# Group-normalised residual block with a dynamic, attention-weighted 1x1 convolution

A Trainium2 kernel in raw Bass, and a series of changes to it. Each change is traced through the code, then its result is given.

The kernel handles two images a turn, with the first and last turns written out and the middle turns in a hardware loop on the sync, scalar, vector and tensor engines. The sync engine streams `x` into the 14 slots of `xs`. The vector engine takes statistics, forms the attentions and mixes four weight sets, while ScalarE normalises chunks and writes the float16 high parts of values, from which the vector engine forms the low parts. The tensor engine multiplies the parts into seven PSUM banks, ScalarE evacuates them into `y`, and the vector engine adds `y` onto the residual in the ring. GpSimd prepares the batch-norm constants and adds the first image's residual by accumulating DMAs. All ordering across engines is by hand-placed semaphores.

## The inputs

The reference program's inputs, by name, type and shape:

~~~text
x: float32 [32, 512, 56, 56]
L0_conv_fc_w: float32 [32, 512]
L0_conv_abn_g: float32 [32]
L0_conv_abn_b: float32 [32]
L0_conv_abn_m: float32 [32]
L0_conv_abn_v: float32 [32]
L0_conv_ch_w: float32 [512, 32]
L0_conv_ch_b: float32 [512]
L0_conv_fl_w: float32 [512, 32]
L0_conv_fl_b: float32 [512]
L0_conv_kn_w: float32 [4, 32]
L0_conv_kn_b: float32 [4]
L0_conv_weight: float32 [4, 512, 512]
L0_conv_bn_g: float32 [512]
L0_conv_bn_b: float32 [512]
L0_conv_bn_m: float32 [512]
L0_conv_bn_v: float32 [512]
~~~

## The kernel

This version passes the check below. Parts that the changes do not touch are left out, as marked.

~~~python
import concourse.bass as bass
from concourse import mybir
from contextlib import ExitStack
P = 128
GROUP = 16
HIDDEN = 32
KERNELS = 4
CHUNKS = 7
RING = 2 * CHUNKS
BANKS = 7
HEAD_PADDING = 12
X_SCALE = 256.0
W_TOP = 2.0 ** 15
GN_EPS = 1e-5
BN_EPS = 1e-5
def columns(ct):
    sizes = [("fc", ct * HIDDEN), ("bn_v", ct), ("abn_v", HIDDEN), ("abn_g", HIDDEN), ("abn_b", HIDDEN),
             ("abn_m", HIDDEN), ("bn_g", ct), ("bn_b", ct), ("bn_m", ct),
             ("heads", (2 * ct + KERNELS) * (HIDDEN + 1)), ("ident", P)]
    at, where = 0, {}
    for name, n in sizes:
        where[name] = (at, at + n)
        at += n
    return where, at
class Turn:
    def __init__(self, engine, i):
        self.engine, self.i, self.known = engine, i, {}
    def at(self, per_turn, c):
        if isinstance(self.i, int):
            return self.i * per_turn + c
        if per_turn not in self.known:
            self.known[per_turn] = self.engine.snap(self.i * per_turn)
        return self.known[per_turn] + c
def build(nc, x, wt, par, out):
    f32, f16 = mybir.dt.float32, mybir.dt.float16
    ALU, ACT, AX = mybir.AluOpType, mybir.ActivationFunctionType, mybir.AxisListType
    B, C, HW = x.shape
    CT = C // P
    COLS = HW // CHUNKS
    TURNS = B // 2
    HEADS = 2 * CT + KERNELS
    where, n_par = columns(CT)
    x_d = x.rearrange("b (t p) n -> b p t n", p=P)
    out_d = out.rearrange("b (t p) n -> b p t n", p=P)
    ctx = ExitStack()
    with ctx:
        def sb(name, shape, dt=f32):
            return ctx.enter_context(nc.sbuf_tensor(name, shape, dt))
        def sem(name):
            return ctx.enter_context(nc.semaphore(name))
        xs = sb("x_ring", [P, 2, CT, HW])
        xn = sb("x_norm", [P, 2, CT, COLS])
        xhi = sb("x_hi", [P, 2, CT, COLS], f16)
        xlo = sb("x_lo", [P, 2, CT, COLS], f16)
        y = sb("y", [P, 2, CT, COLS])
        w = sb("weight", [P, CT, KERNELS, CT, P])
        mix = sb("mixed_weight", [P, CT, CT, P])
        whi = sb("w_hi", [P, 2, CT, CT, P], f16)
        wlo = sb("w_lo", [P, 2, CT, CT, P], f16)
        pa = sb("params", [P, n_par])
        ones = sb("ones", [P, P])
        bst = sb("chunk_stats", [P, 2, CT, CHUNKS, 6])
        SQ = 32
        mv = sb("mean_var", [P, SQ // 2, 2])
        turned = sb("turned_mean_var", [P, SQ])
        group_sum = sb("group_sums", [P, 2, SQ // GROUP])
        back = sb("group_mean_rows", [P, 2, SQ // GROUP, GROUP])
        away = sb("turned_deviation", [P, SQ])
        spread = sb("turned_spread", [P, SQ])
        grouped = sb("group_mean_var", [P, 2, SQ // 2, 2])
        gm = sb("group_mean", [P, CT])
        dev = sb("mean_deviation", [P, CT])
        ve = sb("var_eps", [P, CT])
        ln = sb("ln_var", [P, CT])
        r0 = sb("rstd_guess", [P, CT])
        tmp = sb("newton", [P, CT])
        rstd = sb("rstd", [P, CT])
        nscale = sb("norm_scale", [P, 2, CT])
        nbias = sb("norm_bias", [P, 2, CT])
        pooled = sb("pooled", [P, CT])
        fcp = sb("fc_pooled", [P, CT, HIDDEN])
        padding = sb("padding", [P, HEAD_PADDING])
        fcs = sb("fc_sums", [P, HIDDEN])
        hid = sb("hidden", [P, HIDDEN + 1])
        prod = sb("head_products", [P, HEADS, HIDDEN + 1])
        fca = sb("fc_scaled", [P, CT, HIDDEN])
        hbias = sb("hidden_bias", [P, HIDDEN])
        z = sb("logits", [P, HEADS])
        kmax = sb("kernel_max", [P, 1])
        ez = sb("exp_logits", [P, HEADS])
        sig = sb("sigmoids", [P, 2 * CT])
        ksum = sb("kernel_sum", [P, 1])
        katt = sb("kernel_att", [P, KERNELS])
        catt = sb("channel_att_scaled", [P, CT])
        oscale = sb("out_scale", [P, 2, CT])
        V36 = CT + HIDDEN
        v_all = sb("bn_vars", [P, V36])
        ln_all = sb("bn_ln", [P, V36])
        r_all = sb("bn_guess", [P, V36])
        t_all = sb("bn_newton", [P, V36])
        rs_all = sb("bn_rstd", [P, V36])
        inv = sb("bn_scale", [P, CT])
        arow = sb("abn_scale", [P, HIDDEN])
        obias = sb("out_bias", [P, CT])
        wsum = sb("weight_abs_sums", [P, CT])
        wsum1 = sb("weight_abs_sum", [P, 1])
        wtop = sb("weight_top", [1, 1])
        wall = sb("weight_top_all", [P, 1])
        wscale = sb("weight_scale", [P, 1])
        acc = [ctx.enter_context(nc.psum_tensor(f"product_{k}", [P, 512], f32)) for k in range(BANKS)]
        small = ctx.enter_context(nc.psum_tensor("small", [P, 512], f32))
        hid_p = small[:, 256:256 + HIDDEN]
        top_row, top_all = small[0:1, 64:64 + P], small[:, 200:201]
        BLOCK_W = KERNELS * CT * P
        xn_free = xn[:, :, :, :].rearrange("p a t n -> p (a t n)")[:, 0:BLOCK_W]
        xhi0 = whi[:, 1].rearrange("p o t c -> p (o t c)")[:, 0:CT * COLS].rearrange("p (t n) -> p t n", t=CT)
        xlo0 = wlo[:, 1].rearrange("p o t c -> p (o t c)")[:, 0:CT * COLS].rearrange("p (t n) -> p t n", t=CT)
        xn0 = y[:, 1]
        awake = ones[:, :].bitcast(f16)
        def by_block(tile):
            return tile[:, :, :, :].rearrange("p o t c -> p o (t c)")
        def p_(name):
            return pa[:, where[name][0]:where[name][1]]
        def ring(slot):
            u, n = divmod(slot, CHUNKS)
            return xs[:, u, :, n * COLS:(n + 1) * COLS]
        params_in = sem("params_in")
        heads_in = sem("heads_in")
        weight_in = [sem(f"weight_in_{o}") for o in range(CT)]
        piece_in = [sem(f"piece_in_{j}") for j in range(4 * CT)]
        tile_stats = sem("tile_stats")
        chunk_in = [sem(f"chunk_in_{k}") for k in range(RING)]
        chunk_out = [sem(f"chunk_out_{k}") for k in range(RING)]
        order = sem("vector_order")
        stats_done = sem("stats_done")
        wsum_ready = sem("wsum_ready")
        catt_ready = sem("catt_ready")
        oscale_ready = sem("oscale_ready")
        first_w_ready = sem("first_w_ready")
        wtop_ready = sem("wtop_ready")
        const_ready = sem("const_ready")
        means_ready = sem("means_ready")
        mv_clear = sem("mv_clear")
        var_ready = sem("var_ready")
        norm_ready = sem("norm_ready")
        pooled_ready = sem("pooled_ready")
        logits_ready = sem("logits_ready")
        att_ready = sem("att_ready")
        mix_ready = sem("mix_ready")
        first_mix_ready = sem("first_mix_ready")
        wlo_ready = sem("wlo_ready")
        lo_ready = sem("lo_ready")
        add_done = sem("add_done")
        ln_ready = sem("ln_ready")
        guess_ready = sem("guess_ready")
        exp_ready = sem("exp_ready")
        mix0_ready = sem("mix0_ready")
        whi_ready = sem("whi_ready")
        abs_done = sem("abs_done")
        first_whi_ready = sem("first_whi_ready")
        xn_ready = sem("xn_ready")
        first_xn_ready = sem("first_xn_ready")
        hi_ready = sem("hi_ready")
        evac_done = sem("evac_done")
        bn_order = sem("bn_order")
        bn_vars_ready = sem("bn_vars_ready")
        bn_guess_ready = sem("bn_guess_ready")
        bn_ready = sem("bn_ready")
        fca_ready = sem("fca_ready")
        xn0_ready = sem("xn0_ready")
        first_hi_ready = sem("first_hi_ready")
        first_mix0_ready = sem("first_mix0_ready")
        residual_in = sem("residual_in")
        tail_biased = sem("tail_biased")
        tail_done = [sem(f"tail_done_{t}") for t in range(CT)]
        tail_out = [sem(f"tail_out_{t}") for t in range(CT)]
        mm_done = sem("mm_done")
        top_moved = sem("top_moved")
        hid_done = sem("hid_done")
        block = ctx.enter_context(nc.Block())
        NORM_AHEAD, SPLIT_AHEAD = 2, 1
        EARLY_ADDS = CHUNKS
        PIECES = [(0, 0, 1), (0, 1, 3), (0, 3, 5), (0, 5, 7), (1, 0, 2), (1, 2, 4), (1, 4, 6), (1, 6, 7),
                  (2, 0, 1), (2, 1, 3), (2, 3, 5), (2, 5, 7), (3, 0, 2), (3, 2, 4), (3, 4, 6), (3, 6, 7)]
        @block.sync
        def _(sp):
            def load(b, slot):
                n = slot % CHUNKS
                sp.dma_start(ring(slot), x_d[b, :, :, n * COLS:(n + 1) * COLS]).then_inc(chunk_in[slot], 16)
            small_end = where["bn_m"][1]
            for j, (t, n, end) in enumerate(PIECES):
                if j == 12:
                    sp.dma_start(pa[:, 0:small_end], par[:, 0:small_end]).then_inc(params_in, 16)
                cols = slice(n * COLS, end * COLS)
                sp.dma_start(xs[:, 0, t, cols], x_d[0, :, t, cols]).then_inc(piece_in[j], 16)
            sp.dma_start(pa[:, small_end:], par[:, small_end:]).then_inc(heads_in, 16)
            for o in range(CT):
                sp.dma_start(w[:, o], wt[:, o]).then_inc(weight_in[o], 16)
            for slot in range(CHUNKS, RING):
                load(1, slot)
            def refill(s):
                if s < 2:
                    sp.wait_ge(first_hi_ready, CT * (s + 1))
                if s == 0:
                    sp.wait_ge(xn0_ready, CT)
                elif s == 1:
                    sp.wait_ge(first_xn_ready, 1)
                else:
                    sp.wait_ge(xn_ready, s + 1)
                load(2, s)
            def product_alone(s):
                sp.wait_ge(evac_done, BANKS + CT * (s + 1))
                sp.dma_start(out_d[0, :, :, s * COLS:(s + 1) * COLS], y[:, s % 2]).then_inc(chunk_out[s], 16)
            def first_half():
                refill(0)
                refill(1)
                refill(2)
                product_alone(0)
                product_alone(1)
                for s in range(3, CHUNKS):
                    refill(s)
                    product_alone(s - 1)
                product_alone(CHUNKS - 1)
            def body(i, last, first=False):
                turn = Turn(sp, i)
                if first:
                    first_half()
                for s in range(EARLY_ADDS if first else 0, RING - 1 if last else RING):
                    n = s % CHUNKS
                    b = 2 * i + s // CHUNKS
                    sp.wait_ge(add_done, turn.at(2 * RING, 4 + 2 * (s + 1)))
                    sp.dma_start(out_d[b, :, :, n * COLS:(n + 1) * COLS], ring(s)).then_inc(chunk_out[s], 16)
                    if not last:
                        sp.wait_ge(chunk_out[s], turn.at(16, 16))
                        load(b + 2, s)
            body(0, False, True)
            with sp.Fori(1, TURNS - 1) as i:
                body(i, False)
            body(TURNS - 1, True)
            for t in range(CT):
                sp.wait_ge(tail_done[t], 1)
                sp.dma_start(out_d[B - 1, :, t, (CHUNKS - 1) * COLS:], ring(RING - 1)[:, t]).then_inc(tail_out[t], 16)
            for s in range(RING):
                sp.wait_ge(chunk_out[s], 16 * (TURNS if s < RING - 1 else TURNS - 1))
            for t in range(CT):
                sp.wait_ge(tail_out[t], 16)
        @block.scalar
        def _(act):
            def norm(turn, f, t, fresh=False):
                u = f // CHUNKS % 2
                if t == 0:
                    act.wait_ge(norm_ready, turn.at(2, f // CHUNKS + 1))
                    if not fresh:
                        act.wait_ge(lo_ready, turn.at(RING, f - 1))
                ins = nc.scalar.activation(xn[:, f % 2, t], ring(f % RING)[:, t], ACT.Identity,
                                           bias=nbias[:, u, t:t + 1], scale=nscale[:, u, t:t + 1])
                if t == CT - 1:
                    ins.then_inc(xn_ready, 1)
            def split(turn, f):
                act.wait_ge(xn_ready, turn.at(RING, f + 1))
                nc.scalar.activation(xhi[:, f % 2], xn[:, f % 2], ACT.Copy).then_inc(hi_ready, 1)
            def evacuate(turn, s, t, first):
                k = 4 * s + t
                u = s // CHUNKS
                act.wait_ge(mm_done, turn.at(4 * RING, k + 1))
                if first and s < 2 + EARLY_ADDS:
                    if s >= 2 and t == 0:
                        act.wait_ge(chunk_out[s - 2], 16)
                elif t % 2 == 0:
                    act.wait_ge(add_done, turn.at(2 * RING, 2 * s + t // 2 + 1))
                nc.scalar.activation(y[:, s % 2, t], acc[k % BANKS][:, 0:COLS], ACT.Identity,
                                     bias=obias[:, t:t + 1], scale=oscale[:, u, t:t + 1]).then_inc(evac_done, 1)
            def guess(turn, b):
                act.wait_ge(var_ready, turn.at(2, b + 1))
                nc.scalar.activation(ln[:, :], ve[:, :], ACT.Ln).then_inc(ln_ready, 1)
                act.wait_ge(ln_ready, turn.at(2, b + 2))
                nc.scalar.activation(r0[:, :], ln[:, :], ACT.Exp, scale=-0.5).then_inc(guess_ready, 1)
            def exponentials(turn, b):
                act.wait_ge(logits_ready, turn.at(2, b + 1))
                nc.scalar.activation(ez[:, :], z[:, :], ACT.Exp, scale=-1.0).then_inc(exp_ready, 1)
            def first_mix(turn, b):
                act.wait_ge(att_ready, turn.at(2, b + 1))
                if b or not isinstance(turn.i, int):
                    act.wait_ge(wlo_ready, turn.at(2, b))
                nc.scalar.activation(by_block(mix), w[:, :, 0].rearrange("p o t c -> p o (t c)"), ACT.Copy,
                                     scale=katt[:, 0:1]).then_inc(mix0_ready, 1)
            def split_weight(turn, b):
                act.wait_ge(mix_ready, turn.at(2, b))
                for t in range(CT):
                    nc.scalar.activation(whi[:, b % 2, :, t], mix[:, :, t], ACT.Copy,
                                         scale=catt[:, t:t + 1]).then_inc(whi_ready, 1)
            def top(o):
                act.wait_ge(weight_in[o], 16)
                if o:
                    act.wait_ge(abs_done, o)
                nc.scalar.activation(xn_free, w[:, o].rearrange("p k t c -> p (k t c)"), ACT.Abs,
                                     accum_out=wsum[:, o:o + 1]).then_inc(abs_done, 1)
            def first_hi(s, t):
                if s == 0 and t == 0:
                    act.wait_ge(norm_ready, 1)
                nc.scalar.activation(xhi0[:, t] if s == 0 else xhi[:, 1, t], ring(s)[:, t], ACT.Identity,
                                     bias=nbias[:, 0, t:t + 1], scale=nscale[:, 0, t:t + 1]).then_inc(first_hi_ready, 1)
            def mix_first(o):
                if o == 2:
                    act.wait_ge(att_ready, 1)
                nc.scalar.activation(mix[:, o], w[:, o, 0], ACT.Copy,
                                     scale=katt[:, 0:1]).then_inc(first_mix0_ready, 1)
            def weight_hi(o):
                if o == 0:
                    act.wait_ge(catt_ready, 1)
                act.wait_ge(first_mix_ready, o + 1)
                for t in range(CT):
                    nc.scalar.activation(whi[:, 0, o, t], mix[:, o, t], ACT.Copy,
                                         scale=catt[:, t:t + 1]).then_inc(first_whi_ready, 1)
# ... lines 315 to 381 left out
        def _(dve):
            done = [0]
            def step(ins):
                done[0] += 1
                ins.then_inc(order, 1)
            def after(turn, younger=0):
                dve.wait_ge(order, turn.at(2 * STEPS, done[0] - younger))
            STEPS = 28 + CT
            def stats(turn, f, t):
                if t == 0:
                    loads_before = f // RING + (1 if f % RING >= CHUNKS else 0)
                    dve.wait_ge(chunk_in[f % RING], turn.at(16, 16 * loads_before))
                ins = nc.vector.bn_stats(bst[:, f // CHUNKS % 2, t, f % CHUNKS], ring(f % RING)[:, t])
                if t == CT - 1:
                    ins.then_inc(stats_done, 1)
# ... lines 397 to 416 left out
            def split(turn, f):
                dve.wait_ge(hi_ready, turn.at(RING, f + 1))
                nc.vector.tensor_tensor(xlo[:, f % 2], xn[:, f % 2], xhi[:, f % 2], ALU.subtract).then_inc(lo_ready, 1)
            def add(turn, s, half):
                dve.wait_ge(evac_done, turn.at(4 * RING, BANKS + 4 * s + 2 * half + 2))
                two = slice(2 * half, 2 * half + 2)
                nc.vector.tensor_tensor(ring(s)[:, two], ring(s)[:, two], y[:, s % 2, two], ALU.add).then_inc(add_done, 1)
            def newton(turn, r, guess_, v, t):
                step(nc.vector.tensor_tensor(t, guess_, guess_, ALU.mult))
                after(turn)
                step(nc.vector.tensor_tensor(t, t, v, ALU.mult))
                after(turn)
                step(nc.vector.tensor_scalar(t, t, -0.5, 1.5, ALU.mult, ALU.add))
                after(turn)
                step(nc.vector.tensor_tensor(r, guess_, t, ALU.mult))
                after(turn)
            def stats_complete(turn, b):
                dve.wait_ge(stats_done, turn.at(RING, CHUNKS * (b + 1)))
            def channel_means(turn, b):
                for t in range(CT):
                    ins = nc.vector.bn_aggr(mv[:, t], bst[:, b % 2, t].rearrange("p c k -> p (c k)"))
                ins.then_inc(means_ready, 1)
            def halves(tile):
                return tile.rearrange("p (g c) -> p g c", c=GROUP)
            def group_mean(turn, b):
                dve.wait_ge(means_ready, turn.at(2, b + 1))
                step(nc.vector.transpose(turned[:, :], mv[:, :, :].rearrange("p t k -> p (t k)")))
                after(turn)
                step(nc.vector.reduce_sum(group_sum[:, 0], halves(turned[:, :]), AX.X))
                after(turn)
                step(nc.vector.tensor_scalar(back[:, 0], group_sum[:, 0].unsqueeze(2).to_broadcast([P, SQ // GROUP, GROUP]),
                                             1.0 / GROUP, None, ALU.mult))
                after(turn)
            def group_var(turn, b):
# ... lines 451 to 462 left out
                nc.vector.scalar_tensor_tensor(out=ve[:, :], in0=grouped[:, 0, 0:CT, 1], scalar=GN_EPS,
                                               in1=grouped[:, 1, 0:CT, 0], op0=ALU.add,
                                               op1=ALU.add).then_inc(var_ready, 1)
                step(nc.vector.tensor_tensor(dev[:, :], mv[:, 0:CT, 0], grouped[:, 0, 0:CT, 0], ALU.subtract))
                step(nc.vector.tensor_copy(gm[:, :], grouped[:, 0, 0:CT, 0]))
            def norms(turn, b):
# ... lines 469 to 474 left out
                step(nc.vector.tensor_tensor(fcp[:, :, :], fca[:, :, :],
                                             pooled[:, :].unsqueeze(2).to_broadcast([P, CT, HIDDEN]), ALU.mult))
                after(turn)
                nc.vector.tensor_reduce(fcs[:, :], fcp[:, :, :].rearrange("p t a -> p a t"), AX.X,
                                        ALU.add).then_inc(pooled_ready, 1)
                nc.vector.scalar_tensor_tensor(out=nbias[:, u], in0=gm[:, :], scalar=-1.0, in1=nscale[:, u],
                                               op0=ALU.mult, op1=ALU.mult).then_inc(norm_ready, 1)
            def logits(turn, b):
                dve.wait_ge(hid_done, turn.at(2, b + 1))
                step(nc.vector.tensor_tensor(hid[:, 0:HIDDEN], hid_p, hbias[:, :], ALU.add))
                after(turn)
                step(nc.vector.scalar_tensor_tensor(out=prod[:, :, :],
                                                    in0=hid[:, :].unsqueeze(1).to_broadcast([P, HEADS, HIDDEN + 1]),
                                                    scalar=0.0, in1=p_("heads").rearrange("p (j a) -> p j a", a=HIDDEN + 1),
                                                    op0=ALU.max, op1=ALU.mult))
                after(turn)
                step(nc.vector.tensor_reduce(z[:, :], prod[:, :, :], AX.X, ALU.add))
                after(turn)
                step(nc.vector.reduce_max(kmax[:, :], z[:, 2 * CT:HEADS], AX.X))
                after(turn)
                nc.vector.tensor_scalar(z[:, 2 * CT:HEADS], z[:, 2 * CT:HEADS], kmax[:, 0:1], -1.0,
                                        ALU.subtract, ALU.mult).then_inc(logits_ready, 1)
            def attentions(turn, b):
                dve.wait_ge(exp_ready, turn.at(2, b + 1))
                step(nc.vector.reduce_sum(ksum[:, :], ez[:, 2 * CT:HEADS], AX.X))
                step(nc.vector.tensor_scalar(sig[:, :], ez[:, 0:2 * CT], 1.0, None, ALU.add))
                after(turn, 1)
                step(nc.vector.reciprocal(ksum[:, :], ksum[:, :]))
                after(turn, 1)
                step(nc.vector.reciprocal(sig[:, :], sig[:, :]))
                after(turn, 1)
                nc.vector.tensor_scalar(katt[:, :], ez[:, 2 * CT:HEADS], ksum[:, 0:1], None,
                                        ALU.mult).then_inc(att_ready, 1)
            def scaled_attentions(turn, b):
                after(turn)
                step(nc.vector.tensor_tensor(oscale[:, b % 2], sig[:, CT:2 * CT], inv[:, :], ALU.mult))
                return nc.vector.tensor_scalar(catt[:, :], sig[:, 0:CT], wscale[:, 0:1], None, ALU.mult)
            def mix_kernel(turn, b, k):
# ... lines 513 to 517 left out
                ins = nc.vector.scalar_tensor_tensor(out=by_block(mix), in0=w[:, :, k].rearrange("p o t c -> p o (t c)"),
                                                     scalar=katt[:, k:k + 1], in1=by_block(mix),
                                                     op0=ALU.mult, op1=ALU.add)
                if k == KERNELS - 1:
                    ins.then_inc(mix_ready, 1)
                else:
                    step(ins)
            def split_weight(turn, b, t):
                if t == 0:
                    dve.wait_ge(mix_ready, turn.at(2, b))
                dve.wait_ge(whi_ready, turn.at(2 * CT, CT * b + t + 1))
                ins = nc.vector.scalar_tensor_tensor(out=wlo[:, b % 2, :, t], in0=mix[:, :, t], scalar=catt[:, t:t + 1],
                                                     in1=whi[:, b % 2, :, t], op0=ALU.mult, op1=ALU.subtract)
                if t == CT - 1:
                    ins.then_inc(wlo_ready, 1)
                else:
                    step(ins)
            start = Turn(dve, 0)
            dve.sem_inc(add_done, 4 + 2 * EARLY_ADDS)
            for k in range(HEAD_PADDING):
                nc.vector.memset(padding[:, k:k + 1], 0.0)
            nc.vector.memset(mv[:, :, :], 0.0).then_inc(mv_clear, 1)
            nc.vector.memset(hid[:, HIDDEN:HIDDEN + 1], 1.0).then_inc(mv_clear, 1)
            nc.vector.memset(ones[:, :], 1.0).then_inc(const_ready, 1)
            for j in range(len(PIECES)):
                piece_stats(j)
            group_mean(start, 0)
            group_var(start, 0)
            dve.wait_ge(fca_ready, 1)
            norms(start, 0)
            def add_kernel(o, k):
                if k == 1 and o > 1:
                    dve.wait_ge(first_mix0_ready, o - 1)
                else:
                    after(start)
                ins = nc.vector.scalar_tensor_tensor(out=mix[:, o], in0=w[:, o, k], scalar=katt[:, k:k + 1],
                                                     in1=mix[:, o], op0=ALU.mult, op1=ALU.add)
                if k == KERNELS - 1:
                    ins.then_inc(first_mix_ready, 1)
                else:
                    step(ins)
            def first_split(o):
                dve.wait_ge(first_mix_ready, o + 1)
                for t in range(CT):
                    dve.wait_ge(first_whi_ready, CT * o + t + 1)
                    nc.vector.scalar_tensor_tensor(out=wlo[:, 0, o, t], in0=mix[:, o, t], scalar=catt[:, t:t + 1],
                                                   in1=whi[:, 0, o, t],
                                                   op0=ALU.mult, op1=ALU.subtract).then_inc(first_w_ready, 1)
            def first_norm(t):
                if t == 0:
                    dve.wait_ge(norm_ready, 1)
                nc.vector.tensor_scalar(xn0[:, t], ring(0)[:, t], nscale[:, 0, t:t + 1], nbias[:, 0, t:t + 1],
                                        ALU.mult, ALU.add).then_inc(xn0_ready, 1)
            dve.wait_ge(bn_ready, 1)
            dve.wait_ge(heads_in, 16)
            first_norm(0)
            logits(start, 0)
            attentions(start, 0)
            dve.wait_ge(att_ready, 1)
            for o in (0, 1):
                dve.wait_ge(weight_in[o], 16)
                step(nc.vector.tensor_scalar(mix[:, o], w[:, o, 0], katt[:, 0:1], None, ALU.mult))
                if o == 0:
                    for k in range(1, KERNELS):
                        add_kernel(0, k)
            dve.wait_ge(abs_done, CT)
            nc.vector.reduce_sum(wsum1[:, :], wsum[:, :], AX.X).then_inc(wsum_ready, 1)
            add_kernel(1, 1)
            dve.wait_ge(top_moved, 1)
            nc.vector.reduce_max(wtop[:, :], top_row, AX.X).then_inc(wtop_ready, 1)
            first_norm(1)
            dve.wait_ge(top_moved, 2)
            step(nc.vector.tensor_scalar(wall[:, :], top_all, 1e-30, None, ALU.max))
            after(start)
            step(nc.vector.reciprocal(wscale[:, :], wall[:, :]))
            after(start)
            nc.vector.tensor_scalar(catt[:, :], sig[:, 0:CT], wscale[:, 0:1], W_TOP, ALU.mult,
                                    ALU.mult).then_inc(catt_ready, 1)
            add_kernel(1, 2)
            add_kernel(1, 3)
            dve.wait_ge(catt_ready, 1)
            first_split(0)
            step(nc.vector.tensor_scalar(wscale[:, :], wscale[:, :], W_TOP, None, ALU.mult))
            dve.wait_ge(weight_in[2], 16)
            add_kernel(2, 1)
            first_split(1)
            add_kernel(2, 2)
            add_kernel(2, 3)
            dve.wait_ge(weight_in[3], 16)
            add_kernel(3, 1)
            add_kernel(3, 2)
            add_kernel(3, 3)
            first_norm(2)
            first_norm(3)
            first_split(2)
            dve.wait_ge(xn0_ready, CT)
            dve.wait_ge(first_hi_ready, CT)
            nc.vector.tensor_tensor(xlo0, xn0, xhi0, ALU.subtract).then_inc(lo_ready, 1)
            first_split(3)
# ... lines 617 to 625 left out
            def stats_at(s, t):
                u, n = divmod(s, CHUNKS)
                near, far = CHUNKS * (u + 1), CHUNKS * (u + 2)
                whole = {(0, 0): near + 3, (0, 2): near + 4, (1, 0): near + 5, (1, 3): near + 6,
                         (2, 2): far, (4, 0): far + 1, (6, 2): far + 2}
                return [(whole[n, t], tile) for tile in range(CT)] if (n, t) in whole else []
            def first_stats_at(s, t):
                whole = {(0, 0): 7, (0, 1): 8, (0, 2): 9, (0, 3): 10, (2, 2): 11, (2, 3): 12, (3, 0): 13,
                         (3, 2): 14, (5, 0): 15, (6, 2): 16}
                return [(whole[s, t], tile) for tile in range(CT)] if (s, t) in whole else []
            def body(i, last, first=False):
# ... lines 637 to 642 left out
                for s in range(RING):
# ... lines 644 to 646 left out
                    for t in range(CT):
                        if (n, t) == (2, 0) and prepare and at is usual:
                            stats_complete(turn, b)
                        if t == 0 and s and not (first and s - 1 < EARLY_ADDS):
                            add(turn, s - 1, 1)
                        for f, tile in (first_stats_at if first and s < CHUNKS else stats_at)(s, t):
                            if not (last and f >= RING):
# ... lines 654 to 661 left out
                        if t == 2 and not (first and s < EARLY_ADDS) and not (last and s == RING - 1):
                            add(turn, s, 0)
                        if prepare:
                            if (n, t) == at["means"]:
# ... lines 666 to 681 left out
                if not last:
                    add(turn, RING - 1, 1)
                    return
                for t in range(CT):
# ... lines 686 to 688 left out
                    nc.vector.scalar_tensor_tensor(out=ring(RING - 1)[:, t], in0=acc[k % BANKS][:, 0:COLS],
                                                   scalar=oscale[:, 1, t:t + 1], in1=ring(RING - 1)[:, t],
                                                   op0=ALU.mult, op1=ALU.add).then_inc(tail_done[t], 1)
            body(0, False, True)
            with dve.Fori(1, TURNS - 1) as i:
                body(i, False)
            body(TURNS - 1, True)
        @block.gpsimd
        def _(pool):
            done = [0]
            def step(ins):
                done[0] += 1
                ins.then_inc(bn_order, 1)
            def after():
                pool.wait_ge(bn_order, done[0])
            pool.wait_ge(params_in, 16)
            nc.gpsimd.tensor_scalar(v_all[:, :], pa[:, where["bn_v"][0]:where["abn_v"][1]], BN_EPS, None,
                                    ALU.add).then_inc(bn_vars_ready, 1)
            pool.wait_ge(bn_guess_ready, 2)
            step(nc.gpsimd.tensor_tensor(t_all[:, :], r_all[:, :], r_all[:, :], ALU.mult))
            after()
            step(nc.gpsimd.tensor_tensor(t_all[:, :], t_all[:, :], v_all[:, :], ALU.mult))
            after()
            step(nc.gpsimd.tensor_scalar(t_all[:, :], t_all[:, :], -0.5, 1.5, ALU.mult, ALU.add))
            after()
            step(nc.gpsimd.tensor_tensor(rs_all[:, :], r_all[:, :], t_all[:, :], ALU.mult))
            after()
            step(nc.gpsimd.tensor_tensor(arow[:, :], p_("abn_g"), rs_all[:, CT:V36], ALU.mult))
            step(nc.gpsimd.tensor_tensor(inv[:, :], p_("bn_g"), rs_all[:, 0:CT], ALU.mult))
            after()
            nc.gpsimd.tensor_tensor(fca[:, :, :], p_("fc").rearrange("p (t a) -> p t a", t=CT),
                                    arow[:, :].unsqueeze(1).to_broadcast([P, CT, HIDDEN]), ALU.mult).then_inc(fca_ready, 1)
            step(nc.gpsimd.tensor_tensor(hbias[:, :], p_("abn_m"), arow[:, :], ALU.mult))
            step(nc.gpsimd.tensor_tensor(obias[:, :], p_("bn_m"), inv[:, :], ALU.mult))
            after()
            step(nc.gpsimd.tensor_tensor(hbias[:, :], p_("abn_b"), hbias[:, :], ALU.subtract))
            after()
            nc.gpsimd.tensor_tensor(obias[:, :], p_("bn_b"), obias[:, :], ALU.subtract).then_inc(bn_ready, 1)
            pool.wait_ge(norm_ready, 1)
            pool.wait_ge(abs_done, CT)
            pool.wait_ge(catt_ready, 1)
            for t in range(CT):
                ins = nc.gpsimd.tensor_scalar(xn[:, 1, t], ring(1)[:, t], nscale[:, 0, t:t + 1], nbias[:, 0, t:t + 1],
                                              ALU.mult, ALU.add)
            ins.then_inc(first_xn_ready, 1)
            def residual(s):
                cols = slice(s * COLS, (s + 1) * COLS)
                pool.wait_ge(chunk_out[s], 16)
                pool.dma_start(out_d[0, :, :, cols], x_d[0, :, :, cols], accum_op=ALU.add).then_inc(residual_in, 16)
            for s in range(EARLY_ADDS):
                residual(s)
            pool.wait_ge(residual_in, 16 * EARLY_ADDS)
        @block.tensor
        def _(pe):
            def hidden(turn, b):
                pe.wait_ge(pooled_ready, turn.at(2, b + 1))
                nc.tensor.matmul(hid_p, ones[:, :], fcs[:, :], start=True, stop=True).then_inc(hid_done, 1)
            start = Turn(pe, 0)
            pe.wait_ge(heads_in, 16)
            pe.wait_ge(const_ready, 1)
            hidden(start, 0)
            def keep_awake(n):
                for _ in range(n):
                    nc.tensor.matmul(acc[BANKS - 1][:, 0:2 * P], awake[:, 0:P], awake[:, :], start=True, stop=True)
            keep_awake(40)
            pe.wait_ge(wsum_ready, 1)
            nc.tensor.matmul(top_row, wsum1[:, 0:1], p_("ident"), start=True, stop=True).then_inc(top_moved, 1)
            keep_awake(5)
            pe.wait_ge(wtop_ready, 1)
            nc.tensor.matmul(top_all, ones[0:1, :], wtop[0:1, 0:1], start=True, stop=True).then_inc(top_moved, 1)
            keep_awake(9)
            def product(turn, s, o):
                k = 4 * s + o
                u = s // CHUNKS
                if o == 0:
                    if s % CHUNKS == 0:
                        pe.wait_ge(wlo_ready, turn.at(2, u + 1))
                    pe.wait_ge(lo_ready, turn.at(RING, s + 1))
                pe.wait_ge(evac_done, turn.at(4 * RING, k + 1))
                bank = acc[k % BANKS][:, 0:COLS]
                for t in range(CT):
                    hi, lo = xhi[:, s % 2, t], xlo[:, s % 2, t]
                    nc.tensor.matmul(bank, whi[:, u, o, t], hi, start=(t == 0), stop=False)
                    nc.tensor.matmul(bank, whi[:, u, o, t], lo, start=False, stop=False)
                    ins = nc.tensor.matmul(bank, wlo[:, u, o, t], hi, start=False, stop=(t == CT - 1))
                ins.then_inc(mm_done, 1)
            def first_bank(s, o):
                return acc[(CT * s + o) % BANKS][:, 0:COLS]
            def first_high(s, o, t):
                if t == 0:
                    pe.wait_ge(evac_done, CT * s + o + 1)
                hi = xhi0[:, t] if s == 0 else xhi[:, 1, t]
                pe.wait_ge(first_hi_ready, CT * s + t + 1)
                pe.wait_ge(first_whi_ready, CT * o + t + 1)
                nc.tensor.matmul(first_bank(s, o), whi[:, 0, o, t], hi, start=(t == 0), stop=False)
            def first_weight_low(s, o, t):
                hi = xhi0[:, t] if s == 0 else xhi[:, 1, t]
                pe.wait_ge(first_w_ready, CT * o + t + 1)
                nc.tensor.matmul(first_bank(s, o), wlo[:, 0, o, t], hi, start=False, stop=False)
            def first_low(s, o):
                lo = xlo0 if s == 0 else xlo[:, 1]
                pe.wait_ge(lo_ready, s + 1)
                for t in range(CT):
                    ins = nc.tensor.matmul(first_bank(s, o), whi[:, 0, o, t], lo[:, t], start=False, stop=(t == CT - 1))
                ins.then_inc(mm_done, 1)
# ... lines 794 to 822 left out
            def body(i, last, first=False):
                turn = Turn(pe, i)
                if first:
                    first_products()
                for s in range(2 if first else 0, RING):
                    n, b = s % CHUNKS, s // CHUNKS + 1
                    prepare = not (last and b == 2)
                    for o in range(CT):
                        product(turn, s, o)
                        if prepare and (n, o) == ((4, 1) if first and b == 1 else (3, 2)):
                            hidden(turn, b)
            body(0, False, True)
            with pe.Fori(1, TURNS - 1) as i:
                body(i, False)
            body(TURNS - 1, True)
def kernel(x, L0_conv_fc_w, L0_conv_abn_g, L0_conv_abn_b, L0_conv_abn_m, L0_conv_abn_v, L0_conv_ch_w, L0_conv_ch_b,
# ... lines 839 to 844 left out
    B, C, H, W = x.shape
    CT = C // P
    where, n_par = columns(CT)
    f = np.float32
    par = np.zeros((P, n_par), f)
    def put(name, a):
        a = np.asarray(a)
        lo, hi = where[name]
        par[:, lo:hi] = a.reshape(-1, hi - lo)
    def by_channel(a):
        a = np.asarray(a)
        return np.swapaxes(a.reshape(CT, P, *a.shape[1:]), 0, 1)
    def everywhere(a):
        a = np.asarray(a)
        return np.broadcast_to(a, (P, *a.shape))
    put("fc", by_channel(np.asarray(L0_conv_fc_w).T))
    heads = np.concatenate([by_channel(L0_conv_ch_w), by_channel(L0_conv_fl_w), everywhere(L0_conv_kn_w)], 1)
    biases = np.concatenate([by_channel(L0_conv_ch_b), by_channel(L0_conv_fl_b), everywhere(L0_conv_kn_b)], 1)
    put("heads", np.concatenate([heads, biases[:, :, None]], 2))
    for name, a in (("g", L0_conv_abn_g), ("b", L0_conv_abn_b), ("m", L0_conv_abn_m), ("v", L0_conv_abn_v)):
        put("abn_" + name, everywhere(a))
    for name, a in (("g", L0_conv_bn_g), ("b", L0_conv_bn_b), ("m", L0_conv_bn_m), ("v", L0_conv_bn_v)):
        put("bn_" + name, by_channel(a))
    put("ident", np.eye(P, dtype=f))
    wt = np.asarray(L0_conv_weight).reshape(KERNELS, CT, P, CT, P)
    wt = np.ascontiguousarray(wt.transpose(4, 1, 0, 3, 2))
    nc = bacc.Bacc("TRN2", target_bir_lowering=False, num_devices=1)
    arrays = {"x": np.ascontiguousarray(x.reshape(B, C, H * W)), "wt": wt, "par": par}
    args = [nc.dram_tensor(n, a.shape, mybir.dt.from_np(a.dtype), kind="ExternalInput").ap() for n, a in arrays.items()]
    out = nc.dram_tensor("out", (B, C, H * W), mybir.dt.float32, kind="ExternalOutput").ap()
# ... lines 875 to 878 left out
~~~

## The check

Each version is built for the chip and then run in the instruction-level simulator with its race detector on. The run must end, and the outputs must be finite and agree with the reference within bounds. A version can fail by a data race (a PSUM bank conflict among them), a semaphore race, a deadlock, NaN or inf, wrong values, a read of memory that it has not written, or a refusal by the build. The simulator fills memory that was never written with NaN and refuses most reads of bytes that still belong to an earlier tile.

## Change 1, to the kernel above

~~~diff
--- before.py
+++ after.py
@@ -14,9 +14,9 @@
 GN_EPS = 1e-5
 BN_EPS = 1e-5
 def columns(ct):
-    sizes = [("fc", ct * HIDDEN), ("bn_v", ct), ("abn_v", HIDDEN), ("abn_g", HIDDEN), ("abn_b", HIDDEN),
-             ("abn_m", HIDDEN), ("bn_g", ct), ("bn_b", ct), ("bn_m", ct),
-             ("heads", (2 * ct + KERNELS) * (HIDDEN + 1)), ("ident", P)]
+    sizes = [("fc", ct * HIDDEN), ("heads", (2 * ct + KERNELS) * (HIDDEN + 1)),
+             ("bn_v", ct), ("abn_v", HIDDEN), ("abn_g", HIDDEN), ("abn_b", HIDDEN), ("abn_m", HIDDEN),
+             ("bn_g", ct), ("bn_b", ct), ("bn_m", ct), ("ident", P)]
     at, where = 0, {}
     for name, n in sizes:
         where[name] = (at, at + n)
@@ -125,7 +125,6 @@
             u, n = divmod(slot, CHUNKS)
             return xs[:, u, :, n * COLS:(n + 1) * COLS]
         params_in = sem("params_in")
-        heads_in = sem("heads_in")
         weight_in = [sem(f"weight_in_{o}") for o in range(CT)]
         piece_in = [sem(f"piece_in_{j}") for j in range(4 * CT)]
         tile_stats = sem("tile_stats")
@@ -187,13 +186,10 @@
             def load(b, slot):
                 n = slot % CHUNKS
                 sp.dma_start(ring(slot), x_d[b, :, :, n * COLS:(n + 1) * COLS]).then_inc(chunk_in[slot], 16)
-            small_end = where["bn_m"][1]
             for j, (t, n, end) in enumerate(PIECES):
-                if j == 12:
-                    sp.dma_start(pa[:, 0:small_end], par[:, 0:small_end]).then_inc(params_in, 16)
                 cols = slice(n * COLS, end * COLS)
                 sp.dma_start(xs[:, 0, t, cols], x_d[0, :, t, cols]).then_inc(piece_in[j], 16)
-            sp.dma_start(pa[:, small_end:], par[:, small_end:]).then_inc(heads_in, 16)
+            sp.dma_start(pa[:, :], par).then_inc(params_in, 16)
             for o in range(CT):
                 sp.dma_start(w[:, o], wt[:, o]).then_inc(weight_in[o], 16)
             for slot in range(CHUNKS, RING):
@@ -569,7 +565,6 @@
                 nc.vector.tensor_scalar(xn0[:, t], ring(0)[:, t], nscale[:, 0, t:t + 1], nbias[:, 0, t:t + 1],
                                         ALU.mult, ALU.add).then_inc(xn0_ready, 1)
             dve.wait_ge(bn_ready, 1)
-            dve.wait_ge(heads_in, 16)
             first_norm(0)
             logits(start, 0)
             attentions(start, 0)
@@ -744,7 +739,7 @@
                 pe.wait_ge(pooled_ready, turn.at(2, b + 1))
                 nc.tensor.matmul(hid_p, ones[:, :], fcs[:, :], start=True, stop=True).then_inc(hid_done, 1)
             start = Turn(pe, 0)
-            pe.wait_ge(heads_in, 16)
+            pe.wait_ge(params_in, 16)
             pe.wait_ge(const_ready, 1)
             hidden(start, 0)
             def keep_awake(n):
~~~

The two loads of `pa` become a single load behind the pieces of `x`, counted on `params_in`; `heads_in` goes, and `columns` places "heads" after "fc". Two things are to be checked: whether `bn_ready` orders the whole load before `logits` reads `p_("heads")` on the vector engine, and whether every other reader of `pa`, such as the `top_row` matmul with `p_("ident")`, runs behind `params_in`.

`logits` takes `p_("heads")` as `in1` of its second instruction. The vector engine reaches its first `logits` only past `dve.wait_ge(bn_ready, 1)`, and `bn_ready` is raised once, by the last subtraction into `obias` on GpSimd. The GpSimd stream opens with `pool.wait_ge(params_in, 16)`, and `params_in` now counts the one load `sp.dma_start(pa[:, :], par)`. The DMA page of the Trainium skill says that only the full 16 shows that all data has landed. With `CT` at 4, all 796 columns are therefore in `pa` at `bn_ready` 1, "heads" at 128 to 524 among them.

The other printed readers of `pa` are the GpSimd instructions behind that opening wait and the `top_row` matmul, which follows `pe.wait_ge(params_in, 16)`. "bn_v" and "abn_v" stay adjacent, at 524 to 560, so `v_all` still gets its 36 columns. The sync engine issues the load before its own first wait, in `refill(0)`, so `params_in` reaches 16 and each of these waits passes.

Verdict: it passes the check.

Result: the version passed the check.

## Change 2, to the kernel above

~~~diff
--- before.py
+++ after.py
@@ -14,9 +14,9 @@
 GN_EPS = 1e-5
 BN_EPS = 1e-5
 def columns(ct):
-    sizes = [("fc", ct * HIDDEN), ("bn_v", ct), ("abn_v", HIDDEN), ("abn_g", HIDDEN), ("abn_b", HIDDEN),
-             ("abn_m", HIDDEN), ("bn_g", ct), ("bn_b", ct), ("bn_m", ct),
-             ("heads", (2 * ct + KERNELS) * (HIDDEN + 1)), ("ident", P)]
+    sizes = [("fc", ct * HIDDEN), ("heads", (2 * ct + KERNELS) * (HIDDEN + 1)),
+             ("bn_v", ct), ("abn_v", HIDDEN), ("abn_g", HIDDEN), ("abn_b", HIDDEN), ("abn_m", HIDDEN),
+             ("bn_g", ct), ("bn_b", ct), ("bn_m", ct), ("ident", P)]
     at, where = 0, {}
     for name, n in sizes:
         where[name] = (at, at + n)
@@ -569,7 +569,6 @@
                 nc.vector.tensor_scalar(xn0[:, t], ring(0)[:, t], nscale[:, 0, t:t + 1], nbias[:, 0, t:t + 1],
                                         ALU.mult, ALU.add).then_inc(xn0_ready, 1)
             dve.wait_ge(bn_ready, 1)
-            dve.wait_ge(heads_in, 16)
             first_norm(0)
             logits(start, 0)
             attentions(start, 0)
~~~

The "heads" columns move up behind "fc" in `columns`, which leaves "ident" alone past `small_end`, and the vector engine's wait on `heads_in` is dropped. Two things are to be checked: whether the "heads" columns that `logits` reads are loaded under `params_in` and ordered before it through `bn_ready`, and whether the `top_row` matmul's read of `p_("ident")` stays behind `heads_in`.

With `CT` at 4, "fc" takes columns 0 to 128 and "heads" 128 to 524, and "bn_m" ends at 668, so `small_end` is 668. The load at `j == 12` moves `pa[:, 0:small_end]` and raises `params_in` by 16, which brings all 396 "heads" columns in under that count. GpSimd opens with `pool.wait_ge(params_in, 16)`, and its last subtraction into `obias` raises `bn_ready`. The vector engine keeps `dve.wait_ge(bn_ready, 1)` ahead of its first `logits`, so `p_("heads")` is read only after those columns have landed.

The second load, `pa[:, small_end:]`, now carries columns 668 to 796, which is "ident" alone, and raises `heads_in` by 16. The one printed reader of "ident" is the `top_row` matmul, which stands in the tensor stream after `pe.wait_ge(heads_in, 16)`. Both loads are issued ahead of the sync engine's first wait, so both counts reach 16. The host fills `par` by name through the same `columns`, so its contents move with the layout.

Verdict: it passes the check.

Result: the version passed the check.

## Change 3, to the kernel above

~~~diff
--- before.py
+++ after.py
@@ -569,7 +569,6 @@
                 nc.vector.tensor_scalar(xn0[:, t], ring(0)[:, t], nscale[:, 0, t:t + 1], nbias[:, 0, t:t + 1],
                                         ALU.mult, ALU.add).then_inc(xn0_ready, 1)
             dve.wait_ge(bn_ready, 1)
-            dve.wait_ge(heads_in, 16)
             first_norm(0)
             logits(start, 0)
             attentions(start, 0)
~~~

The vector engine no longer waits on `heads_in` before `first_norm(0)` and `logits(start, 0)`; the loads and the tensor engine's wait on `heads_in` stay. Two things are to be checked: whether `first_norm(0)` and the start of `logits` touch nothing that the second load of `pa` writes, and whether the `hid_done` awaited in `logits` is raised only after `heads_in` has reached 16.

The second load writes columns 272 to 796 of `pa`, with `CT` at 4: "heads" and "ident". `first_norm(0)` waits for `norm_ready`, reads `ring(0)[:, 0]`, `nscale` and `nbias`, and writes `xn0[:, 0]`, a view of `y`. `logits` then waits on `hid_done`, and its first instruction reads `hid_p` and `hbias`; `p_("heads")` enters only with the second. Nothing ahead of the `hid_done` wait touches the loaded columns.

For `logits(start, 0)` that wait asks for a count of 1. `hid_done` is raised only by the matmul in `hidden`, and the first call, `hidden(start, 0)`, stands in the tensor stream after `pe.wait_ge(heads_in, 16)`. A count of 1 therefore means that all 16 increments of the second load have arrived. Later `logits` calls follow in the same vector stream.

The tensor engine also needs `const_ready` and `pooled_ready` at 1; the vector engine raises both before it reaches `logits`, so the two engines do not wait on each other.

Verdict: it passes the check.

Result: the version passed the check.
